# A change to a kernel

A Trainium2 kernel in raw Bass. Each change is traced through the code before it is run; then its result is given, and at the end why.

## The inputs

From the reference program:

~~~python
kernel_name = 'mk_seq_postln_d1_jaxref_r8_6734e9'
~~~

The reference program's inputs, by name, type and shape:

~~~text
L0_attn_x: float32 [8, 256, 128]
L0_attn_Wq: float32 [128, 128]
L0_attn_bq: float32 [128]
L0_attn_Wk: float32 [128, 8]
L0_attn_bk: float32 [8]
L0_attn_Wv: float32 [128, 8]
L0_attn_bv: float32 [8]
L0_attn_Wo: float32 [128, 128]
L0_attn_bo: float32 [128]
L0_ffn_g1: float32 [128]
L0_ffn_g2: float32 [128]
L0_ffn_wq: float32 [128, 1024]
L0_ffn_wk: float32 [128, 256]
L0_ffn_wv: float32 [128, 256]
L0_ffn_wo: float32 [1024, 128]
L0_ffn_router_w: float32 [128, 8]
L0_ffn_router_b: float32 [8]
L0_ffn_w1: float32 [8, 128, 256]
L0_ffn_w2: float32 [8, 128, 256]
L0_ffn_w3: float32 [8, 256, 128]
~~~

## The kernel

This version passes the check below. Parts that the changes do not touch are left out, as marked.

~~~python
from contextlib import ExitStack
import numpy as np
import concourse.bass as bass
from concourse import mybir
F32 = mybir.dt.float32
F32R = mybir.dt.float32r
BF16 = mybir.dt.bfloat16
ALU = mybir.AluOpType
ACT = mybir.ActivationFunctionType
AX = mybir.AxisListType
P = 128
NB, T, C = 8, 256, 128
NT = T // P
NTILES = NB * NT
H = 16
DA = C // H
DB = 64
HKV = 4
G = H // HKV
E, HID = 8, 256
# ... lines 21 to 26 left out
COUNT = [hi - lo + E - 1 for lo, hi in PASSES]
START = [0, COUNT[0]]
ROWS = P * 4 * E
assert P * sum(COUNT) < ROWS
GROUPS = [(i, list(range(START[i] + k, START[i] + min(k + 2, COUNT[i])))) for i in range(2) for k in range(0, COUNT[i], 2)]
NG = len(GROUPS)
# ... lines 33 to 39 left out
DIAG0, OFF, DIAG1 = 0, 1, 2
BLOCKS = {DIAG0: (0, 0), OFF: (0, 1), DIAG1: (1, 1)}
CHUNKS = [(DIAG0, 0), (DIAG0, 1), (OFF, 0), (DIAG1, 0), (OFF, 1), (DIAG1, 1)]
KINDS_A = [DIAG0, OFF, DIAG1]
CHUNKS_A = [(kind, half) for kind in KINDS_A for half in range(2)]
# ... lines 45 to 55 left out
AHEAD = {"PA": 4, "MA": 3, "SA": 3, "TA": 2, "PB": 2, "MB": 1, "SB": 0, "TB": -1}
# ... lines 57 to 81 left out
        self.banks, self.at = banks, {}
# ... lines 83 to 95 left out
        self.at[step, name] = len(self.at)
# ... lines 97 to 102 left out
RING = Ring(4)
def consts():
# ... lines 105 to 122 left out
    before = np.tile(P * np.tri(E, k=-1, dtype=np.float32).reshape(1, -1), (P, 1))
# ... lines 124 to 126 left out
    add_row = np.eye(P)
    add_row[0] = 1.0
    by_query = np.where(p[None, :] > p[:, None], NEG, 0.0)
    by_key = by_query.T.copy()
    top_row = np.zeros((P, P))
    top_row[0] = 1.0
# ... lines 133 to 140 left out
CB_ID, CB_ADD, CB_QMASK, CB_KMASK, CB_ONES, CB_TRI, CB_TOP = (P * i for i in range(7))
# ... lines 142 to 144 left out
E_A, E_B = len(CHUNKS_A), len(CHUNKS)
NROW = 3 * DA
HA = H + 1
HK = HID // P
RG = P // 4
# ... lines 150 to 154 left out
def build(nc, x, Wq, bq, Wk, bk, Wv, bv, Wo, bo, g1, g2, wq, wk, wv, wo, router_w, router_b,
          w1, w2, w3, cf, cb, out):
    with ExitStack() as ctx:
# ... lines 158 to 161 left out
        def rows(dram, lo, hi):
# ... lines 163 to 167 left out
        def sem(name):
            return ctx.enter_context(nc.semaphore(name))
        ps_st = psum("ps_st", [P, 2, 2, 512])
        ps_r = psum("ps_r", [P, RING.banks, 512])
# ... lines 172 to 182 left out
        before = cft[:, CF_BEFORE:CF_BEFORE + E * E].rearrange("p (e f) -> p e f", e=E)
        places = cft[:, CF_PLACES:CF_PLACES + sum(COUNT)]
        ident_b = cbt[:, CB_ID:CB_ID + P]
        add_row = cbt[:, CB_ADD:CB_ADD + P]
        qmask = cbt[:, CB_QMASK:CB_QMASK + P]
        kmask = cbt[:, CB_KMASK:CB_KMASK + P]
        top_row = cbt[:, CB_TOP:CB_TOP + P]
# ... lines 190 to 194 left out
        wqkv = sb("wqkv", [P, (H + 2 * HKV) * DB])
        wob = sb("wob", [P, H * DB // P, C])
# ... lines 197 to 203 left out
        kq_a = sb("kq_a", [P, E * HID], F32R)
        qta = kq_a[:, 0:4 * T].rearrange("p (b t) -> p b t", b=4)
        kta = kq_a[:, 4 * T:].rearrange("p (a t) -> p a t", a=4)
        lg_all = sb("lg_all", [P, NTILES, E])
        xT_a = sb("xT_a", [P, T])
        xT_b = sb("xT_b", [P, T])
        qbuf = [sb(f"qbuf{u}", [P, H * T], F32R) for u in range(2)]
        qhi = [b[:, 0:H // 2 * T].rearrange("p (j t) -> p j t", j=H // 2) for b in qbuf]
        qta_1 = qbuf[1][:, 0:4 * T].rearrange("p (b t) -> p b t", b=4)
        kta_1 = qbuf[1][:, 4 * T:8 * T].rearrange("p (a t) -> p a t", a=4)
        qlo = [b[:, H // 2 * T:].rearrange("p (j t) -> p j t", j=H // 2) for b in qbuf]
        kbuf = [sb(f"kbuf{u}", [P, 4 * T + HKV // 2 * T], F32R) for u in range(2)]
        kdiag = [b[:, 0:4 * T].rearrange("p (j b t) -> p j b t", j=HKV // 2, b=2) for b in kbuf]
        klo = [b[:, 4 * T:].rearrange("p (j t) -> p j t", j=HKV // 2) for b in kbuf]
        pt = sb("pt", [P, 4, H, P])
        nrow = sb("nrow", [P, H, T], BF16)
# ... lines 220 to 223 left out
        qkr = sb("qkr", [P, NT, QB + HKV * DB])
# ... lines 225 to 234 left out
        vb = [sb(f"vb{u}", [P, NT, HKV, DB]) for u in range(2)]
        pvb = [sb(f"pvb{u}", [P, HKV // 2, NT, 512]) for u in range(2)]
        smb = sb("smb", [P, NT, 512])
        flat2 = sb("flat2", [P, E * HID])
        flat0, flat1 = (b[:, :, :, :].rearrange("p a b c -> p (a b c)") for b in pvb)
        qz = flat2[:, 0:NT * H * RG].rearrange("p (t h r) -> p t h r", t=NT, h=H)
        oa_tok = flat2[:, NT * H * RG:NT * H * RG + NT * C].rearrange("p (t h d) -> p t h d", t=NT, h=H)
        prod_a = flat2[:, NT * (H * RG + C):NT * (H * RG + C + 2 * QA)].rearrange("p (i t k) -> p i t k", i=2, t=NT)
        w12_flat = pt[:, 2:4].rearrange("p a h t -> p (a h t)")
        w12 = w12_flat.rearrange("p (e w n) -> p e w n", e=E, w=2)
        w3_flat = flat0[:, 0:E * HID // P * C]
        w3s = flat0[:, 0:E * HID // P * C].rearrange("p (e k c) -> p e k c", e=E, k=HID // P)
        zeros = flat1[:, 0:4 * C]
        flat_q = qkr[:, :, :].rearrange("p t n -> p (t n)")
        xe = [flat_q[:, 0:COUNT[0] * C].rearrange("p (t c) -> p t c", c=C),
              flat1[:, 0:COUNT[1] * C].rearrange("p (t c) -> p t c", c=C)]
        ysb = flat_q[:, COUNT[0] * C:COUNT[0] * C + 4 * C].rearrange("p (a t c) -> p a t c", a=2, c=C)
        xgT = [xT_a, xT_b]
        flat_p = [pt[:, i].rearrange("p h t -> p (h t)") for i in range(2)]
        yg = [flat_p[i][:, 0:(hi - lo) * C].rearrange("p (t c) -> p t c", c=C) for i, (lo, hi) in enumerate(PASSES)]
        gated, hid = (flat2[:, 1024 * i:1024 * (i + 1)].rearrange("p (a t n) -> p a t n", a=2, t=2) for i in range(2))
        hidT = pvs[:, :, :].rearrange("p a (t k c) -> p a t k c", t=2, k=HK)
        asb = prod[:, :, :].rearrange("p a (t n) -> p a t n", t=2)
        sums = sb("sums", [2 * H, P])
        oT = sb("oT", [P, HKV // 2, NT, G, P])
        flat_w = wqkv[:, :]
        oT_last = [[x.rearrange("p (g c) -> p g c", g=G) for x in y]
# ... lines 262 to 268 left out
        xfT = sb("xfT", [P, T])
# ... lines 270 to 275 left out
        both = sb("both", [P, NT])
# ... lines 277 to 294 left out
        fits, score = (late[:, at:at + 2 * NTILES].rearrange("p (k t) -> p k t", k=2) for at in (736, 1220))
        inv_t = sb("inv_t", [P, 512 // RG])
        wy, wx = (late[:, at:at + NTILES] for at in (768, 784))
# ... lines 298 to 314 left out
        yg_last = [sem("yg_last0"), sem("yg_last1")]
        fin_in, fin_act = sem("fin_in"), sem("fin_act")
        f_var, f_ln, f_r0, f_root = sem("f_var"), sem("f_ln"), sem("f_r0"), sem("f_root")
        inv_sb = sem("inv_sb")
        id_in, w_in, c_in, bias_in = sem("id_in"), sem("w_in"), sem("c_in"), sem("bias_in")
        first_bias, late_bias = sem("first_bias"), sem("late_bias")
        wb_in = sem("wb_in")
        w12_in, w3_in = sem("w12_in"), sem("w3_in")
        wo_in = sem("wo_in")
        x0_in, x_in = sem("x0_in"), sem("x_in")
        prep = sem("prep")
        zeroed = sem("zeroed")
        full = sem("full")
        free = [sem(f"free{b}") for b in range(RING.banks)]
        sc_a, sc_b = sem("sc_a"), sem("sc_b")
        probs_a, probs_b = sem("probs_a"), sem("probs_b")
# ... lines 331 to 359 left out
        def pt_b(kind):
            return pt[:, kind % 2]
        def pt_a(kind):
            return pt[:, 2 + kind % 2]
        def counted(part):
            lo, hi = PARTS[part]
            return ps_r[:, RING.bank(ROUTED[part], f"cnt{part}"), 0:2 * (hi - lo) * E] \
                .rearrange("p (k t e) -> p k t e", k=2, t=hi - lo)
        def ranked(i):
            lo, hi = PASSES[i]
            return ps_r[:, RING.bank(ROUTED[i], f"rk{i}"), 0:(hi - lo + 1) * E].rearrange("p (t e) -> p t e", e=E)
        def emptied(eng, s, name):
            eng.wait_ge(free[RING.bank(s, name)], RING.freed(s, name) + 1)
        def filled(eng, s, name):
            eng.wait_ge(full, RING.full(s, name))
            return RING.bank(s, name)
        block = ctx.enter_context(nc.Block())
        @block.sync
        def _(sp):
# ... lines 379 to 390 left out
            for to, of in ((wqkv[:, 0:H * DB], wq), (wqkv[:, H * DB:QB], wk), (wqkv[:, QB:], wv),
# ... lines 392 to 395 left out
                nc.sync.dma_start(to, of).then_inc(wb_in, 16)
# ... lines 397 to 416 left out
            def row_of_max_a(s, t):
                emptied(sp, s, f"nm{t}")
                rows = queries_a(s + AHEAD["MA"])[NROW::RG, :, P * t:P * (t + 1)]
                nc.sync.dma_start(rows.bitcast(F32), nega[t][:, :].bitcast(F32)).then_inc(r_dma[t], 16)
            for s in range(FIRST, NB):
                on = stages(s)
                if s + AHEAD["TA"] == NB:
                    sp.wait_ge(x1_in, NB)
                    for i, w in enumerate((w1, w2)):
                        nc.sync.dma_start(w12[:, :, i, :], w.rearrange("e c h -> c e h")).then_inc(w12_in, 16)
# ... lines 427 to 462 left out
        def _(pool):
# ... lines 464 to 475 left out
            def spread_a(n):
# ... lines 477 to 487 left out
                nc.gpsimd.tensor_tensor(places[:, :, :, DA:2 * DA], one, hi_k, ALU.subtract).then_inc(kz_in, 1)
# ... lines 489 to 513 left out
            def gather(k, i, landed):
                nc.gpsimd.indirect_dma_start(yg[i][:, k - PASSES[i][0], :], None, ys_dram[i][:, :],
                                             bass.IndirectOffsetOnAxis(gidx[:, k:k + 1], 0)).then_inc(landed, 16)
# ... lines 517 to 569 left out
            for a in range(2):
                pool.wait_ge(ys_dma[a], 16 * ((NG + 1 - a) // 2))
# ... lines 572 to 575 left out
        def _(pe):
            order = iter(RING.at)
            def fill(s, name):
                assert next(order) == (s, name)
                b, f = RING.bank(s, name), RING.freed(s, name)
                if f > 0:
                    pe.wait_ge(free[b], f)
# ... lines 583 to 604 left out
            def scores_a(s, c):
                n = s + AHEAD["SA"]
                kind = KINDS_A[c]
                kt, qt = BLOCKS[kind]
                if n or c:
                    pe.wait_ge(probs_a, E_A * n + 2 * c)
                if c == 0 and s >= 0:
                    pe.wait_ge(probs_b, E_B * (s + 1))
                pe.wait_ge(r_dma[qt], 16 * (n + 1))
# ... lines 614 to 616 left out
                for a in range(4):
                    rows = slice(RG * a, RG * a + NROW + 1)
# ... lines 619 to 623 left out
            def values_a(s, qt):
# ... lines 625 to 628 left out
                pe.wait_ge(probs_a, E_A * n + (2 if qt == 0 else E_A))
# ... lines 630 to 722 left out
            def logits(s):
                o = fill(s, "lg")
                emptied(pe, s, "xfT")
# ... lines 726 to 754 left out
            def wide_weights(s, qt):
                pe.wait_ge(probs_b, s * E_B + (2, NCH)[qt])
                for k in range(HKV // 2):
                    o = fill(s, f"ws{qt}{k}")
                    blocks = [DIAG0] if qt == 0 else [OFF, DIAG1]
                    for j, kind in enumerate(blocks):
                        for b in range(2):
                            hk = 2 * k + b
                            mm = nc.tensor.matmul(o[DB * b:DB * (b + 1), :], ones_f[:, 0:DB],
                                                  pt_b(kind)[:, G * hk:G * (hk + 1), :], start=j == 0,
                                                  stop=j == len(blocks) - 1, tile_position=(0, DB * b))
                    mm.then_inc(full, 1)
            def scores(s, pair):
# ... lines 768 to 771 left out
                banks = [[ps_st[:, c % 2, b, :].rearrange("p (h t) -> p h t", h=G) for b in range(2)] for c in chunks]
                for c, o in zip(chunks, banks):
                    kind, half = CHUNKS[c]
                    kt, qt = BLOCKS[kind]
                    if c < 2:
                        pe.wait_ge(probs_a, E_A * min(s + AHEAD["SA"] - 1, NB - 1) + (E_A - 1 + c))
                    if s or c > 1:
                        pe.wait_ge(probs_b, E_B * s + (c - 1))
                    for b in range(2):
                        hk = 2 * half + b
                        nc.tensor.matmul(o[b], top_row if kind == OFF else add_row,
                                         nrow[:, G * hk:G * (hk + 1), P * qt:P * (qt + 1)], start=True, stop=False)
                for c, o in zip(chunks, banks):
                    kind, half = CHUNKS[c]
                    kt, qt = BLOCKS[kind]
                    kk, qq = slice(P * kt, P * (kt + 1)), slice(P * qt, P * (qt + 1))
                    for kl, ql in ((False, False), (True, False), (False, True)):
                        for b in range(2):
                            rows = slice(DB * b, DB * (b + 1))
                            k = klo[u][rows, half, kk] if kl else kdiag[u][rows, half, b, kk]
                            q = (qlo if ql else qhi)[u][rows, half::2, qq]
                            mm = nc.tensor.matmul(o[b], k, q, start=False, stop=ql, tile_position=(DB * b, 0))
                    mm.then_inc(sc_b, 1)
# ... lines 795 to 807 left out
            def max_rows(s):
                o = fill(s, "nmT")
                emptied(pe, s, "bm11")
                nc.tensor.transpose(o[0:NT * H, 0:P], rmax[:, :], ident).then_inc(full, 1)
            def values(s, i):
                if "SB" not in stages(s):
                    return
                qt, pair = i // 2, i % 2
                o = fill(s, f"bv{i}")
                pe.wait_ge(probs_b, s * E_B + (1, 2, 4, NCH)[i])
                blocks = [(DIAG0, 0)] if qt == 0 else [(OFF, 0), (DIAG1, 1)]
                for j, (kind, kt) in enumerate(blocks):
                    for b in range(2):
                        hk = 2 * pair + b
                        mm = nc.tensor.matmul(o[DB * b:DB * (b + 1), :], vb[s % 2][:, kt, hk, :],
                                              pt_b(kind)[:, G * hk:G * (hk + 1), :], start=j == 0,
                                              stop=j == len(blocks) - 1, tile_position=(0, DB * b))
                mm.then_inc(full, 1)
            def weights(s, qt):
                if "SB" not in stages(s):
                    return
                if s == NB - 1:
                    wide_weights(s, qt)
                    return
                o = fill(s, f"sm{qt}")
                blocks = [DIAG0] if qt == 0 else [OFF, DIAG1]
                for j, kind in enumerate(blocks):
                    for hk in range(HKV):
                        mm = nc.tensor.matmul(o[RG * hk:RG * (hk + 1), :], ones_f[:, 0:RG],
                                              pt_b(kind)[:, G * hk:G * (hk + 1), :], start=j == 0,
                                              stop=j == len(blocks) - 1, tile_position=(0, RG * hk))
                mm.then_inc(full, 1)
            def project(s, t):
                if t == 0:
                    emptied(pe, s, "bx")
                for i in range(3):
                    o = fill(s, f"p{t}{i}")
                    nc.tensor.matmul(o, xT_b[:, P * t:P * (t + 1)], wqkv[:, 512 * i:512 * (i + 1)],
# ... lines 846 to 923 left out
            def step(s):
# ... lines 925 to 979 left out
                if s == NB - 1:
                    turn_slots(0, *GROUPS[0])
# ... lines 982 to 1018 left out
            def turn_slots(n, i, g):
                for k, (lo, hi) in enumerate(CHUNKS_X[i]):
                    if lo <= g[0] < hi:
                        pe.wait_ge(xe_in[i][k], 16)
                o = fill(NB, f"xg{n}")
                for t, tile in enumerate(g):
                    mm = nc.tensor.transpose(o[:, P * t:P * (t + 1)], xe[i][:, tile - START[i], :], ident)
                mm.then_inc(full, 1)
            expert = {}
            def find_experts(n):
                tiles = [tile for _, g in GROUPS[n:n + 2] for tile in g]
                if tiles:
                    pe.wait_ge(map_in, GROUPS[min(n + 1, NG - 1)][0] + 1)
                    _, at = nc.values_load_multi_w_load_instructions(
                        tmap[0:1, tiles[0]:tiles[-1] + 1], engines=[mybir.EngineType.PE],
                        min_val=0, max_val=(E - 1) * HID)
                    expert.update(zip(tiles, at))
            for s in range(FIRST, NB):
                step(s)
            def up(n, i, g):
                emptied(pe, NB, f"xg{n}")
                if n > 1:
                    pe.wait_ge(prod_e, n - 1)
                for t, tile in enumerate(g):
                    mm = nc.tensor.matmul(ps_st[:, n % 2, t, :], xgT[n % 2][:, P * t:P * (t + 1)],
                                          w12_flat[:, bass.ds(expert[tile] * 2, 2 * HID)], start=True, stop=True)
                mm.then_inc(up_full, 1)
            def turn_hidden(n, g):
                pe.wait_ge(hid_in, n + 1)
                o = fill(NB, f"ht{n}").rearrange("p (t k c) -> p t k c", t=2, k=HK)
                for t in range(len(g)):
                    for k in range(HK):
                        mm = nc.tensor.transpose(o[:, t, k, :], hid[:, n % 2, t, P * k:P * (k + 1)], ident)
                mm.then_inc(full, 1)
            def down(n, g):
                emptied(pe, NB, f"ht{n}")
                o = fill(NB, f"dn{n}")
                for t, tile in enumerate(g):
                    at = expert.pop(tile)
                    for k in range(HK):
                        mm = nc.tensor.matmul(o[:, C * t:C * (t + 1)], hidT[:, n % 2, t, k, :],
                                              w3_flat[:, bass.ds(at + C * k, C)], start=k == 0, stop=k == HK - 1)
                mm.then_inc(full, 1)
            def between(n, half):
                for at, name in BETWEEN.get((n, half), []):
                    if name == "cnt1":
                        counts(1)
                    if name == "rk1":
                        ranks(1)
                    if name == "xfT":
                        turn_tokens(at)
                    if name == "lg":
                        logits(at)
            pe.wait_ge(w12_in, 32)
            pe.wait_ge(w3_in, 16)
            pe.wait_ge(probs_b, NB * E_B)
            for n, (i, g) in enumerate(GROUPS):
                up(n, i, g)
                if n % 2:
                    find_experts(n + 1)
                between(n, 0)
                if n > 0:
                    turn_hidden(n - 1, GROUPS[n - 1][1])
                if n + 1 < NG:
                    turn_slots(n + 1, *GROUPS[n + 1])
                if n > 1:
                    down(n - 2, GROUPS[n - 2][1])
                between(n, 1)
            turn_hidden(NG - 1, GROUPS[NG - 1][1])
            down(NG - 2, GROUPS[NG - 2][1])
            down(NG - 1, GROUPS[NG - 1][1])
        @block.vector
        def _(dve):
            def newton(root, chain, at):
                nc.vector.tensor_tensor(root.a[:, :], root.r0[:, :], root.r0[:, :], ALU.mult).then_inc(chain, 1)
                dve.wait_ge(chain, at + 1)
                nc.vector.tensor_tensor(root.a[:, :], root.a[:, :], root.v[:, :], ALU.mult).then_inc(chain, 1)
                dve.wait_ge(chain, at + 2)
                nc.vector.tensor_scalar(root.a[:, :], root.a[:, :], -0.5, 1.5, ALU.mult, ALU.add).then_inc(chain, 1)
                dve.wait_ge(chain, at + 3)
                nc.vector.tensor_tensor(root.r[:, :], root.r0[:, :], root.a[:, :], ALU.mult).then_inc(chain, 1)
                dve.wait_ge(chain, at + 4)
            def mean_square(src, root, chain, at, var):
# ... lines 1102 to 1104 left out
                dve.wait_ge(chain, at + 2)
# ... lines 1106 to 1115 left out
            for k, rows in enumerate((slice(RG, 2 * RG), slice(2 * RG, P), slice(2 * RG, P))):
                nc.vector.tensor_tensor(bias[rows, :], bias[rows, :], bias3[rows, :], ALU.subtract).then_inc(bias_in, 1)
                dve.wait_ge(bias_in, 2 * k + 3)
                nc.vector.tensor_copy(bias3[rows, :], bias[rows, :]).then_inc(bias_in, 1)
                dve.wait_ge(bias_in, 2 * k + 4)
            dve.wait_ge(prep, 2)
            def reduce_rows(s, name, lo, hi, heads_of):
                for i in range(lo, hi):
                    b = filled(dve, s, f"{name}{i}")
                    nc.vector.tensor_reduce(heads_of(i), ps_r[:, b, :].rearrange("p (h k) -> p h k", h=4 if i < 4 else 2),
                                            AX.X, ALU.max).then_inc(free[b], 1)
# ... lines 1127 to 1140 left out
            def rotate_a(s):
                n = s + AHEAD["PA"]
                b = filled(dve, s, "qkv")
# ... lines 1144 to 1151 left out
                half = DA // 2
# ... lines 1153 to 1156 left out
                nc.vector.tensor_copy(va[n % 2][:, :, 0:DA], src[:, :, QA:]).then_inc(free[b], 1)
# ... lines 1158 to 1161 left out
            def normalise_a(s):
                m = s + AHEAD["TA"]
                for t in range(NT):
# ... lines 1165 to 1168 left out
                    nc.vector.tensor_tensor(oa_tok[:, t, :, :], o[:, :, 0:DA],
                                            rda[:, t, :].unsqueeze(2).broadcast_to([P, H, DA]),
                                            ALU.mult).then_inc(free[b], 1)
            def residual_a(s):
# ... lines 1173 to 1177 left out
                for t in range(NT):
                    b = filled(dve, s, f"ao{t}")
                    nc.vector.tensor_tensor(y_a[:, t, :], ps_r[:, b, 0:C], x_all[:, NT * m + t, :],
                                            ALU.add).then_inc(free[b], 1)
# ... lines 1182 to 1205 left out
            def rotate(s, t):
                n = s + AHEAD["PB"]
                for i in range(3):
                    b = filled(dve, s, f"p{t}{i}")
                    at = 6 * n + (3 * t + i)
                    if at > 1:
                        dve.wait_ge(add_in, at - 1)
# ... lines 1213 to 1215 left out
                    half = DB // 2
# ... lines 1217 to 1226 left out
                    nc.vector.tensor_tensor(heads(m2, half, DB), heads(src, 0, half), tab(1, half, DB),
                                            ALU.mult).then_inc(free[b], 1)
            def split(s, t):
                u, n = s % 2, s + AHEAD["PB"]
                for i in range(3):
                    b = RING.bank(s, f"r{t}{i}")
                    dve.wait_ge(hi_in, 6 * n + (3 * t + i + 1))
                    cols = slice(P * t, P * (t + 1))
# ... lines 1235 to 1238 left out
                    else:
                        for k in range(2):
                            half = slice(DB * k, DB * (k + 1))
                            ins = nc.vector.tensor_tensor(klo[u][half, :, cols], src[half, 0:2],
                                                          kdiag[u][half, :, k, cols].bitcast(F32), ALU.subtract)
                    ins.then_inc(free[b], 1)
# ... lines 1245 to 1296 left out
            def step(s):
# ... lines 1298 to 1325 left out
                    if s < 0:
                        normed(n, x1)
                own_maxima_a(s, 4, 6)
                maxima(s, 4, 6)
                if "PB" in on and s >= 0:
                    normed(n, x1)
                own_maxima_a(s, 6, 8)
                if s == NB - 1:
                    invert_weights(s, 1)
                    divide_values(s, 1)
                if "TB" in on:
                    residual(s, m)
                    mean_square(y, root_t, chain_t, CHAIN_B * m, var_t)
                own_maxima_a(s, 8, 10)
                maxima(s, 6, 8)
                if "PB" in on:
# ... lines 1342 to 1356 left out
            at = [0]
            def link(ins):
                at[0] += 1
                ins.then_inc(chain_r, 1)
                dve.wait_ge(chain_r, at[0])
            TT, V = nc.vector.tensor_tensor, nc.vector
            def invert_weights(s, t):
                turned = vb[0][:, :, :, :].rearrange("p t k d -> p (t k d)")
                for k in range(HKV // 2):
                    b = filled(dve, s, f"ws{t}{k}")
                    V.transpose(turned, ps_r[:, b, :]).then_inc(free[b], 1)
                    emptied(dve, s, f"ws{t}{k}")
                    link(V.reciprocal(inv_t[:, :], turned.rearrange("p (j r) -> p j r", r=RG)[:, :, 0]))
                    link(V.transpose(smb[:, k, :].rearrange("p (j r) -> p j r", r=RG),
                                     inv_t[:, :].unsqueeze(2).broadcast_to([P, 512 // RG, RG])))
            def divide_values(s, t):
                emptied(dve, s, ("bv1", "bv3")[t])
                for k in range(HKV // 2):
                    ins = TT(oT_last[k][t], pvb[s % 2][:, k, t, :].rearrange("p (g c) -> p g c", g=G),
                             smb[:, k, :].rearrange("p (g c) -> p g c", g=G), ALU.mult)
                if t == 0:
                    link(ins)
                else:
                    ins.then_inc(last_in, 1)
            def residual(s, m):
                for t in range(NT):
                    b = filled(dve, s, f"bo{t}")
                    TT(y[:, t, :], ps_r[:, b, 0:C], x1_all[:, NT * m + t, :], ALU.add).then_inc(free[b], 1)
                for t in range(NT):
                    emptied(dve, s, f"bo{t}")
                TT(z_all[:, NT * m:NT * (m + 1), :], x1_all[:, NT * m:NT * (m + 1), :], y[:, :, :], ALU.add) \
                    .then_inc(z_in, 1)
            def take_logits(s, m):
                b = filled(dve, s, "lg")
                V.tensor_copy(lg_all[:, NT * m:NT * (m + 1), :],
                              ps_r[:, b, 0:NT * E].rearrange("p (t e) -> p t e", t=NT)).then_inc(free[b], 1)
            def first_choices(part):
                lo, hi = PARTS[part]
                n = hi - lo
                here = slice(lo, hi)
                emptied(dve, (NB0, NB)[part], "lg")
                src = lg_all[:, here, :]
                for k in range(2):
                    link(V.tensor_reduce(top[:, k, here], src, AX.X, ALU.max))
                    link(TT(rt[:, 0, here], src, top[:, k, here].unsqueeze(2).broadcast_to([P, n, E]), ALU.is_equal))
                    link(TT(rt[:, 0, here], rt[:, 0, here], down.unsqueeze(1).broadcast_to([P, n, E]), ALU.mult))
                    link(V.tensor_reduce(ru[:, 0, here], rt[:, 0, here], AX.X, ALU.max))
                    link(TT(oh_b[:, 2 * k, here], rt[:, 0, here], ru[:, 0, here].unsqueeze(2).broadcast_to([P, n, E]),
# ... lines 1405 to 1409 left out
                TT(oh_b[:, 1, here], oh_b[:, 0, here], oh_b[:, 2, here], ALU.add).then_inc(oh_in, 1)
                TT(ru[:, 1, here], top[:, 1, here], top[:, 0, here], ALU.subtract).then_inc(gap_in, 1)
            def admit(part):
                lo, hi = PARTS[part]
                n = hi - lo
                here = slice(lo, hi)
                s = ROUTED[part]
                b = filled(dve, s, f"cnt{part}")
                dve.wait_ge(oh_in, part + 1)
                V.scalar_tensor_tensor(oh[:, :, here], counted(part), float(CAP), oh_b[:, 0::2, here, :],
                                       ALU.is_lt, ALU.mult).then_inc(free[b], 1)
                emptied(dve, s, f"cnt{part}")
                link(TT(rt[:, :, here], oh[:, :, here], iota.unsqueeze(1).unsqueeze(1).broadcast_to([P, 2, n, E]),
                        ALU.mult))
                link(TT(rv[:, here], rt[:, 0, here], rt[:, 1, here], ALU.max))
                link(V.tensor_reduce(slot[:, 0, here], rv[:, here], AX.X, ALU.max))
                TT(chosen[:, here], iota.unsqueeze(1).broadcast_to([P, n, E]),
                   slot[:, 0, here].unsqueeze(2).broadcast_to([P, n, E]), ALU.is_equal).then_inc(ch_in, 1)
            def shares(lo, hi, count):
                here = slice(lo, hi)
# ... lines 1430 to 1432 left out
                link(TT(score[:, 1, here], ru[:, 2, here], score[:, 0, here], ALU.mult))
                link(V.tensor_reduce(fits[:, :, here], oh[:, :, here], AX.X, ALU.add))
                link(TT(fits[:, :, here], fits[:, :, here], score[:, :, here], ALU.mult))
                link(TT(score[:, :, here], score[:, :, here], fits[:, :, here], ALU.subtract))
                link(TT(wy[:, here], fits[:, 0, here], fits[:, 1, here], ALU.add))
                TT(wx[:, here], score[:, 0, here], score[:, 1, here], ALU.add).then_inc(share_in, 1)
            def slots(i):
                lo, hi = PASSES[i]
                n, count = hi - lo, COUNT[i]
                here = slice(lo, hi)
                dve.wait_ge(ch_in, i + 1)
                b = filled(dve, ROUTED[i], f"rk{i}")
                total = ranked(i)[:, n, :]
                link(TT(over[:, :, :], total.unsqueeze(2).broadcast_to([P, E, 4]),
# ... lines 1447 to 1450 left out
                TT(rt[:, 0, here], ranked(i)[:, 0:n, :], first.unsqueeze(1).broadcast_to([P, n, E]), ALU.add) \
                    .then_inc(free[b], 1)
# ... lines 1453 to 1479 left out
            def take_hidden(n, g):
                b = filled(dve, NB, f"ht{n}")
                w = len(g) * HID
                V.tensor_copy(hidT[:, n % 2].rearrange("p t k c -> p (t k c)")[:, 0:w], ps_r[:, b, 0:w]) \
                    .then_inc(free[b], 1)
            def take_outputs(n, g):
# ... lines 1486 to 1488 left out
                V.tensor_copy(ysb[:, n % 2, 0:len(g), :], ps_r[:, b, 0:len(g) * C].rearrange("p (t c) -> p t c", c=C)) \
                    .then_inc(free[b], 1)
            def add_kept(lo, hi, count):
                dve.wait_ge(keep_in, count)
                for k in range(lo, hi):
                    kept = xf[:, k - (NTILES - NT), :] if k >= NTILES - NT else xf_all[:, k, :]
                    ins = TT(z_all[:, k, :], z_all[:, k, :], kept, ALU.add)
# ... lines 1496 to 1518 left out
            def layernorm(f):
                lo, hi = FINAL[f]
                here = slice(lo, hi)
                dve.wait_ge(f_r0, f + 1)
                link(TT(fa[:, here], fr0[:, here], fr0[:, here], ALU.mult))
                link(TT(fa[:, here], fa[:, here], fv[:, here], ALU.mult))
                link(V.tensor_scalar(fa[:, here], fa[:, here], -0.5, 1.5, ALU.mult, ALU.add))
                link(TT(fr[:, here], fr0[:, here], fa[:, here], ALU.mult))
                V.scalar_tensor_tensor(fa[:, here], fmv[:, here, 0], -1.0, fr[:, here], ALU.mult, ALU.mult) \
                    .then_inc(f_root, 1)
                for k in range(lo, BY_ACT[f][0]):
                    ins = V.tensor_scalar(z_all[:, k, :], z_all[:, k, :], fmv[:, k, 0:1], fr[:, k:k + 1],
                                          ALU.subtract, ALU.mult)
                ins.then_inc(fin_in, 1)
            def between(n, half):
                if (n, half) == (0, 1):
# ... lines 1535 to 1537 left out
                if (n, half) == (1, 1):
                    admit(1)
                if (n, half) == (2, 0):
                    slots(1)
                if (n, half) == (8, 1):
                    shares(*PASSES[1], 2)
                if (n, half) == (10, 1):
                    dve.wait_ge(z_in, NB)
                    add_kept(0, 5, 1)
                if (n, half) == (11, 1):
                    add_kept(5, 10, 1)
                if (n, half) == (12, 1):
                    add_kept(10, 16, 3)
                if (n, half) == (15, 1):
# ... lines 1552 to 1558 left out
            filled(dve, NB - 1, "xfT")
            for t in range(NT):
                ins = V.scalar_tensor_tensor(xf[:, t, :], y[:, t, :], root_t.r[:, t:t + 1], g2b[:, :], ALU.mult, ALU.mult)
            ins.then_inc(xf_in, 1)
            for n, (i, g) in enumerate(GROUPS):
                gate(n, g)
                between(n, 0)
                if n > 0:
                    take_hidden(n - 1, GROUPS[n - 1][1])
                if n > 1:
                    take_outputs(n - 2, GROUPS[n - 2][1])
                between(n, 1)
            take_hidden(NG - 1, GROUPS[NG - 1][1])
            take_outputs(NG - 2, GROUPS[NG - 2][1])
            statistics(0)
            take_outputs(NG - 1, GROUPS[NG - 1][1])
            add_outputs(1)
# ... lines 1576 to 1587 left out
        def _(act):
# ... lines 1589 to 1597 left out
            def exp_a(s, c):
                n = s + AHEAD["SA"]
                kind, half = CHUNKS_A[c]
                act.wait_ge(sc_a, n * E_A + c + 1)
                nc.scalar.activation(pt_a(kind)[:, 8 * half:8 * half + 8, :],
                                     ps_st[:, c % 2, :, :].rearrange("p b (h t) -> p (b h) t", h=4),
                                     ACT.Exp, scale=DA ** -0.5).then_inc(probs_a, 1)
            def exp(s, c):
                if "SB" in stages(s):
                    kind, half = CHUNKS[c]
                    act.wait_ge(sc_b, s * E_B + c + 1)
                    nc.scalar.activation(pt_b(kind)[:, 8 * half:8 * half + 8, :],
                                         ps_st[:, c % 2, :, :].rearrange("p b (h t) -> p (b h) t", h=4),
                                         ACT.Exp, scale=DB ** -0.5).then_inc(probs_b, 1)
            def neg_max(s):
                b = filled(act, s, "nmT")
                if s + 1:
                    act.wait_ge(n_dma, 32 * (s + 1))
                nc.scalar.activation(negmax[:, :], ps_r[0:NT * H, b, 0:P], ACT.Copy, scale=-1.0) \
                    .then_inc(free[b], 1)
            def turned_x(s, name, xT):
                b = filled(act, s, name)
                nc.scalar.activation(xT[:, :], ps_r[:, b, 0:T], ACT.Copy).then_inc(free[b], 1)
# ... lines 1621 to 1625 left out
            def turned_a(s, name, to):
                for t in range(NT):
                    b = filled(act, s, f"{name}{t}")
                    nc.scalar.activation(to[:, :, P * t:P * (t + 1)], ps_r[:, b, :].rearrange("p (b t) -> p b t", b=4),
                                         ACT.Copy).then_inc(free[b], 1)
# ... lines 1631 to 1633 left out
            def negate_a(s, t):
                n = s + AHEAD["MA"]
                b = filled(act, s, f"nm{t}")
                if n:
                    act.wait_ge(r_dma[t], 16 * n)
                nc.scalar.activation(nega[t][:, :], ps_r[0:H, b, 0:P], ACT.Copy, scale=-1.0).then_inc(free[b], 1)
            def take_values_a(s, qt):
                b = filled(act, s, f"av{qt}")
                nc.scalar.activation(pvs[:, qt, :], ps_r[:, b, :], ACT.Copy).then_inc(free[b], 1)
            def take_turned(s):
                for t in range(NT):
                    b = filled(act, s, f"ot{t}")
                    nc.scalar.activation(oTa[:, P * t:P * (t + 1)], ps_r[:, b, 0:P], ACT.Copy).then_inc(free[b], 1)
            def take_values(s, i):
                if "SB" in stages(s):
# ... lines 1649 to 1651 left out
                    nc.scalar.activation(pvb[s % 2][:, i % 2, i // 2, :], ps_r[:, b, :], ACT.Copy).then_inc(free[b], 1)
            def take_weights(s, qt):
                if "SB" in stages(s) and s < NB - 1:
# ... lines 1655 to 1657 left out
                    nc.scalar.activation(smb[:, qt, :], ps_r[:, b, :], ACT.Copy).then_inc(free[b], 1)
            def high_parts(s, t):
                u = s % 2
                for i in range(3):
                    b = filled(act, s, f"r{t}{i}")
                    src = ps_r[:, b, :].rearrange("p (j t) -> p j t", j=4)
                    cols = slice(P * t, P * (t + 1))
                    if i < 2:
                        ins = nc.scalar.activation(qhi[u][:, 4 * i:4 * i + 4, cols], src, ACT.Copy)
                    else:
                        for k in range(2):
                            half = slice(DB * k, DB * (k + 1))
                            ins = nc.scalar.activation(kdiag[u][half, :, k, cols], src[half, 0:2], ACT.Copy)
                    ins.then_inc(hi_in, 1)
            def turned_tokens(s):
                b = filled(act, s, "xfT")
                nc.scalar.activation((oTa if s == NB else xfT)[:, :], ps_r[:, b, 0:T], ACT.Copy).then_inc(free[b], 1)
# ... lines 1675 to 1693 left out
            def second_step(s):
                negate_a(s, 0)
                turned_x(s, "ax", xT_a)
# ... lines 1697 to 1705 left out
                turned_x(s + 1, "ax", xT_a)
                negate_a(s + 1, 1)
            def third_step(s):
# ... lines 1709 to 1718 left out
                turned_x(s, "bx", xT_b)
# ... lines 1720 to 1726 left out
            def step(s):
# ... lines 1728 to 1742 left out
                    turned_tokens(NB - 2)
                if "TA" in on:
                    take_turned(s)
                take_values(s, 0)
                if "TA" in on:
                    inverse_root(root_a, var_a, ln_a, r0_a, s + AHEAD["TA"] + 1)
                take_values(s, 1)
                take_weights(s, 0)
                exp(s, 2)
                exp(s, 3)
                take_values(s, 2)
                neg_max_a(s, 0)
                exp(s, 4)
                if "PB" in on:
                    turned_x(s, "bx", xT_b)
                exp(s, 5)
                if "TB" in on and s < NB - 1:
                    inverse_root(root_t, var_t, ln_t, r0_t, m + 1)
                if s == NB - 1:
                    take_slots(0, GROUPS[0][1])
# ... lines 1763 to 1776 left out
                if "PA" in on:
                    turned_x(s, "ax", xT_a)
# ... lines 1779 to 1791 left out
                if "PA" in on:
                    turned_qk_a(s)
            def weigh(lo, hi, count):
                act.wait_ge(gap_in, count)
                nc.scalar.activation(ru[:, 2, lo:hi], ru[:, 1, lo:hi], ACT.Exp).then_inc(e_in, 1)
            def take_slots(n, g):
                b = filled(act, NB, f"xg{n}")
                w = len(g) * P
                nc.scalar.activation(xgT[n % 2][:, 0:w], ps_r[:, b, 0:w], ACT.Copy).then_inc(free[b], 1)
            for s in range(FIRST, NB):
                step(s)
            def copy(n, g):
                act.wait_ge(up_full, n + 1)
                if n > 1:
                    act.wait_ge(prod_e, n - 1)
                t = len(g)
                nc.scalar.activation(asb[:, n % 2, 0:t, :], ps_st[:, n % 2, 0:t, 0:HID], ACT.Copy).then_inc(a_in, 1)
            def gelu(n, g):
                act.wait_ge(prod_e, n + 1)
                if n > 1:
                    filled(act, NB, f"ht{n - 2}")
                t = len(g)
                nc.scalar.activation(hid[:, n % 2, 0:t, :], gated[:, n % 2, 0:t, :], ACT.Gelu).then_inc(hid_in, 1)
            for n, (i, g) in enumerate(GROUPS):
# ... lines 1816 to 1818 left out
                if n + 1 < NG:
                    take_slots(n + 1, GROUPS[n + 1][1])
# ... lines 1821 to 1829 left out
            for f, (lo, hi) in enumerate(FINAL):
# ... lines 1831 to 1842 left out
def kernel(**inputs):
# ... lines 1844 to 1848 left out
    for name, a in [(n, inputs[n]) for n in _NAMES] + [("table_f32", cf), ("table_bf16", cb)]:
        a = np.ascontiguousarray(a)
        arrays[f"in_{name}"] = a
        args.append(nc.dram_tensor(f"in_{name}", a.shape, mybir.dt.from_np(a.dtype), kind="ExternalInput").ap())
    args.append(nc.dram_tensor("out_0", (NB, T, C), F32, kind="ExternalOutput").ap())
# ... lines 1854 to 1856 left out
~~~

## The check

Each version is built for the chip and then run in the instruction-level simulator with its race detector on. The run must end, and the outputs must be finite and agree with the reference within bounds. A version can fail by a data race, a semaphore race, a deadlock, NaN or inf, wrong values, a read of memory that it has not written, or a refusal by the build. The simulator fills memory that was never written with NaN and refuses most reads of bytes that still belong to an earlier tile.

## Change 1, to the kernel above

~~~diff
--- before.py
+++ after.py
@@ -777,10 +777,14 @@
                         pe.wait_ge(probs_a, E_A * min(s + AHEAD["SA"] - 1, NB - 1) + (E_A - 1 + c))
                     if s or c > 1:
                         pe.wait_ge(probs_b, E_B * s + (c - 1))
-                    for b in range(2):
-                        hk = 2 * half + b
-                        nc.tensor.matmul(o[b], top_row if kind == OFF else add_row,
-                                         nrow[:, G * hk:G * (hk + 1), P * qt:P * (qt + 1)], start=True, stop=False)
+                    for turn in range(1 if kind == OFF else 2):
+                        for b in range(2):
+                            hk = 2 * half + b
+                            strip = 0 if kind == OFF else (b + turn) % 2
+                            rows = slice(DB * strip, DB * (strip + 1))
+                            nc.tensor.matmul(o[b], (top_row if kind == OFF else add_row)[rows, :],
+                                             nrow[rows, G * hk:G * (hk + 1), P * qt:P * (qt + 1)],
+                                             start=turn == 0, stop=False, tile_position=(DB * strip, 0))
                 for c, o in zip(chunks, banks):
                     kind, half = CHUNKS[c]
                     kt, qt = BLOCKS[kind]
~~~

### Trace

1. There is one hunk, in the PE function `scores(s, pair)`. The two full-height bias matmuls per chunk (`top_row` or `add_row` against `nrow`) become two matmuls over partitions 0..63 for OFF chunks, and four half-height matmuls for DIAG0 and DIAG1. Touched are `ps_st[:, c % 2, b, :]`, `nrow`, the two tables, `start` flags and `tile_position`. No semaphore, wait or buffer changes. New locals are `turn`, `strip` and an earlier `rows`.

2. Names. Does the inner `rows` or `b` damage later code? The QK loop rebinds `rows = slice(DB * b, DB * (b + 1))` before using it, and its own `for b in range(2)` rebinds `b`. `half` is not reassigned. `banks` was computed before. Nothing leaks.

3. OFF values, chunk 2 (OFF, half 0). `turn` takes only 0, so `strip = 0`, rows 0..63, `start=turn == 0` is True for both banks. `top_row` is `np.zeros((P, P))` with `top_row[0] = 1.0`, so partitions 64..127 contributed only zero times `nrow`. Dropping them leaves `nrow[0, n]` on all 128 output partitions. With 64 contraction rows, the stationary operand is still 128 columns wide, so M = 128 and N = 4*128 = 512, one bank.

4. Diagonal values, chunk 0 (DIAG0, half 0), hk = 0, 1:
   turn 0, b 0: strip 0, bank 0, start True.
   turn 0, b 1: strip 1, bank 1, start True.
   turn 1, b 0: strip 1, bank 0, start False.
   turn 1, b 1: strip 0, bank 1, start False.
   Each bank receives both strips exactly once. `add_row` is the identity with row 0 all ones: strip 0 supplies the common row and outputs 1..63, strip 1 supplies outputs 64..127. The sum equals the old product. The first write to bank 1 comes from partitions 64..127, yet its output is still all 128 partitions; zeros elsewhere are written, not skipped.

5. Could a start flag erase a partial sum? The Trainium skill's PSUM page says the first matmul's clear covers the 2 KiB bank holding its output. Banks 0 and 1 of the chunk are different `ps_st` slices of 512 floats each, so turn 0 for b 1 leaves bank 0's bits alone. Turn 1 finds bits set and adds. QK then uses `start=False`, as before. Splitting one fp32 sum into two additions affects rounding only slightly; a masked score stays hugely negative.

6. Operand legality. The stationary and moving slices both start at partition 0 or 64, and `tile_position=(DB * strip, 0)` is (0, 0) or (64, 0), matching them. The output starts at partition 0, matching column 0. QK already issues K = 64, M = 128 tiles with `tile_position=(DB * b, 0)`. Both tables and `nrow` are bf16, so no dtype pair is new. `nrow` partitions 64..127 were already read by the old 128-partition matmul, so no newly read bytes appear.

7. Row tiles sharing a bank: can turn 0 b 0 (strip 0) and turn 1 b 0 (strip 1) write bank 0 together? The Trainium skill's TensorE page states matmuls start and end in program order, though row tiles overlap. Between these two stands turn 0 b 1, which occupies strip 1 for 512 columns and starts only slightly after the first. Turn 1 b 0 needs strip 1, so it follows that stream. Turn 1 b 1 on strip 0 starts after turn 1 b 0, hence after bank 1's first write has streamed. The `(b + turn) % 2` rotation gives this spacing, but no semaphore enforces it.

8. Boundary with QK. After chunks (0, 1) the last biases are chunk 1 strip 1 then strip 0; QK starts on chunk 0's banks, written earlier. For (2, 3), OFF bank 1 was written from strip 0 and QK b 1 uses strip 1, with four DIAG1 bias matmuls between. Chunk 3's QK comes after six chunk 2 QK matmuls. (4, 5) repeats this. Whether the race detector demands more than queue order across row tiles is not decided by printed code; `scores_a` loops `for a in range(4)` over 32-row groups toward the banks `exp_a` reads, but its matmul lines are left out.

9. Waits. `probs_a` and `probs_b` waits still precede every bias matmul of their chunk, so for s = 0 and c = 2 the wait of 1 precedes the first overwrite, and in the last step likewise. `sc_b` still rides on the last QK matmul, issued after all biases; completion in order covers them. Counts stay 6 per step, so ACT's `s * E_B + c + 1` still matches and no deadlock arises.

10. Weighing: values, flags, operands and counts close. The riskiest access is turn 1's accumulation into a bank first written by the other row tile; the rotation `strip = 0 if kind == OFF else (b + turn) % 2` together with in-order matmuls closes it. The remaining doubt is a strict row-tile check. The forecast is a pass.

Verdict before the run: it passes the check (chance of passing: 85 in 100).

### Result

The version failed with a data race.

~~~text
PsumBankConflict: PSUM bank conflict (core 0): PE WRITE(ps_st) and the earlier PE WRITE(ps_st) both use PSUM bank 0, partitions 0-31, and nothing orders them: the earlier instruction is PE instruction #376 and engine PE is only synchronized with PE instructions through #359. PSUM collision: two Tensor Engine matmuls from different row tiles (stationary operands at SBUF partitions 0 and 64, tiling mode 64x128) write the same PSUM bank quadrant (partitions 0-127 and 0-127) without ordering. The PE array runs different row tiles of one tiling mode concurrently; on trn2 this is NRT error 1004 (PSUM_COLLISION) at 4 or more fp32 columns per matmul and silently wrong sums at 1-2 columns.
Prior Instruction I-1206 :  PE Matmult wait:S[probs_a]>=17 out=[dt.float32@ps_st_set:[[2048, 128], [1, 512]]] in=[dt.bfloat16@nrow_set:[[4096, 64], [256, 4], [1, 128]], dt.bfloat16@cbt_set+128:[[896, 64], [1, 128]]] start_tensor_calc=True stop_tensor_calc=False tile_size=(64, 128) tile_position=(0, 0) 
Current Instruction I-1208 :  PE Matmult out=[dt.float32@ps_st_set:[[2048, 128], [1, 512]]] in=[dt.bfloat16@nrow_set+262144:[[4096, 64], [256, 4], [1, 128]], dt.bfloat16@cbt_set+57472:[[896, 64], [1, 128]]] start_tensor_calc=False stop_tensor_calc=False tile_size=(64, 128) tile_position=(64, 0) 
~~~

## Trying a fix

The message pairs I-1206 and I-1208, both writing `ps_st` bank 0. I-1206, waiting for `probs_a` >= 17, is turn 0, b 0 of chunk 0 at s = 0: strip 0, tile position (0, 0). I-1208 is turn 1, b 0: strip 1, position (64, 0). Program order alone separates them; I-1207 fills the other bank. The changed line `strip = 0 if kind == OFF else (b + turn) % 2` makes two row tiles share a bank. The slip recurs at QK: bank 0 last had strip 1 while QK b 0 uses strip 0, and bank 1, including OFF's from strip 0, meets QK b 1 on strip 1. A repair that keeps the half-height matmuls needs completed bias writes before each change of strip in one bank. One PE semaphore awaited before turn 1 and before QK covers every case and keeps the half-height matmuls.

~~~diff
--- before.py
+++ after.py
@@ -328,4 +328,5 @@
         free = [sem(f"free{b}") for b in range(RING.banks)]
         sc_a, sc_b = sem("sc_a"), sem("sc_b")
+        strip_mm = sem("strip_mm")
         probs_a, probs_b = sem("probs_a"), sem("probs_b")
         xn_in = sem("xn_in")
@@ -765,4 +766,5 @@
                                                   stop=j == len(blocks) - 1, tile_position=(0, DB * b))
                     mm.then_inc(full, 1)
+            strip_at = [0]
             def scores(s, pair):
                 if "SB" not in stages(s):
@@ -779,4 +781,6 @@
                         pe.wait_ge(probs_b, E_B * s + (c - 1))
                     for turn in range(1 if kind == OFF else 2):
+                        if turn:
+                            pe.wait_ge(strip_mm, strip_at[0])
                         for b in range(2):
                             hk = 2 * half + b
@@ -785,5 +789,8 @@
                             nc.tensor.matmul(o[b], (top_row if kind == OFF else add_row)[rows, :],
                                              nrow[rows, G * hk:G * (hk + 1), P * qt:P * (qt + 1)],
-                                             start=turn == 0, stop=False, tile_position=(DB * strip, 0))
+                                             start=turn == 0, stop=False,
+                                             tile_position=(DB * strip, 0)).then_inc(strip_mm, 1)
+                            strip_at[0] += 1
+                pe.wait_ge(strip_mm, strip_at[0])
                 for c, o in zip(chunks, banks):
                     kind, half = CHUNKS[c]
~~~

Each bias matmul raises `strip_mm`, and each wait counts all increments issued so far, so later increments follow the wait. Turn 1 then follows completed turn 0, and QK follows every bias of its pair. The next pair's banks are guarded by the `probs_a` and `probs_b` waits. PE waits only for its own earlier matmuls, so no cycle arises. The total stays near 160. The risks are one more semaphore among left-out ones and a second fault in unseen lines. Chance of passing: 88 in 100.

The patched version passed the check.

The pass bears out that ordering between the strips was missing; the patched version was not run on a chip. The patch cures the fault: bias writes have completed before turn 1 and before QK. It gives up overlap between turn 0 and turn 1 and between the biases and QK, though the two matmuls of one turn, on different strips and banks, may still overlap. It orders a little more than needed, since chunk 0's QK also waits for chunk 1's bias matmuls. The half-height matmuls stay. Neither wait was run alone. The total is exactly 160 if the left-out lines call `scores` for all three pairs of all eight steps.

## Why change 1 failed

The deciding rule is in the message and the Trainium skill's PSUM page: different row tiles of one tiling mode must not write one bank × quadrant unordered. Before the change each bank had one full-height bias matmul, which is not a 64-row tile, and QK pairs bank `b` with rows `DB * b`, so each bank saw one 64-row tile only.

A chip is exposed too: the PSUM page reports error 1004 at four or more columns, and these write 512. Whether the intervening matmul's spacing avoids the overlap there is not run.

The trace in hindsight. Step 7 asked the right question, and step 10 closed it wrongly: the rotation "together with in-order matmuls closes it". Both took program order and the matmul between as enough, although step 7 admitted that "no semaphore enforces it". Streaming being over is not the write being over. The guide quoted on the PSUM page leaves synchronization between row tiles to software.

Step 8 lists the order of the matmuls correctly, but leans on the same spacing. Between an OFF chunk's bank 1 write and its QK `b` = 1 stand only other matmuls and the next chunk's `probs_b` wait, which covers an earlier chunk's exp and not this write. By the same rule the boundaries with QK were likely further conflicts; no run showed them, as the check stopped at the first, and the patched version orders them too. Step 8 also left the detector's demand open on the ground that the matmul lines of `scores_a` are omitted, though the PSUM page already gives the rule. The arithmetic in steps 3 and 4 holds.

To carry over. When a matmul is split over the contraction into row tiles, list for every PSUM bank × quadrant the row tiles that write it, later accumulating matmuls included. Two different ones of one tiling mode need between them a wait or an explicit drain that covers the earlier one's completion; queue order or an intervening matmul is not enough.
